# A change to a kernel

A Trainium2 kernel in raw Bass. Each change is traced through the code before it is run; then its result is given, and at the end why.

## The inputs

From the reference program:

~~~python
kernel_name = 'mk_adaln_d1_jaxref_r8_4522d5'
~~~

The reference program's inputs, by name, type and shape:

~~~text
L0_attn_x: float32 [4, 512, 128]
L0_attn_Wq: float32 [128, 128]
L0_attn_bq: float32 [128]
L0_attn_Wk: float32 [128, 128]
L0_attn_bk: float32 [128]
L0_attn_Wv: float32 [128, 128]
L0_attn_bv: float32 [128]
L0_attn_Wo: float32 [128, 128]
L0_attn_bo: float32 [128]
L0_attn_gamma: float32 [128]
L0_attn_beta: float32 [128]
L0_ffn_gate_w: float32 [128, 8]
L0_ffn_gate_b: float32 [8]
L0_ffn_w1: float32 [8, 128, 512]
L0_ffn_b1: float32 [8, 512]
L0_ffn_w2: float32 [8, 512, 128]
L0_ffn_b2: float32 [8, 128]
L0_ffn_ln_g: float32 [128]
L0_ffn_ln_b: float32 [128]
L0_c: float32 [4, 128]
L0_wmod: float32 [128, 768]
~~~

## The kernel

This version passes the check below. Parts that the changes do not touch are left out, as marked.

~~~python
import math
from contextlib import ExitStack
import concourse.bass as bass
from concourse import mybir
F32 = mybir.dt.float32
F32R = mybir.dt.float32r
ALU = mybir.AluOpType
ACT = mybir.ActivationFunctionType
AX = mybir.AxisListType
P = 128
EPS = 1e-5
TEMP = 0.9
LOWEST = -3.0e38
def ds(i, n=1):
    return bass.ds(i, n)
def build(nc, x, wq, bq, wk, bk, wv, bv, wo, bo, gamma, beta, gate_w, gate_b, w1, b1, w2, b2,
          ln_g, ln_b, c, wmod, out):
    B, T, C = x.shape
    H, DH = 16, C // 16
    E, _, F = w1.shape
    TT = T // P
    NT = B * TT
    QUADS = H // 4
    FC = F // P
    N = B * T
    assert C == P and T == 512 and DH == 8 and FC == 4
    SCALE = float(DH) ** -0.5
    ROW_BQ, ROW_BK, ROW_C, NROWS = E * FC, E * FC + 1, E * FC + 2, E * FC + 2 + B
    Q_PIECE, K_PIECE = (0, 0, 1), (0, 1, 0)
    MAX_ROW = 3 * DH
    Q_ROWS = MAX_ROW + 2
    K_ROWS = P // 4
    ONE = 1
    FILLS = [[(0, 3, 0)], [(1, 3, 0)], [(0, 2, 0), (0, 0, 384)], [(1, 2, 0), (1, 0, 384)],
             [(2, 3, 0)], [(3, 3, 0)], [(2, 2, 0), (2, 0, 384)], [(3, 2, 0), (3, 0, 384)],
             [(0, 1, 0), (2, 1, 256)], [(1, 1, 0), (3, 1, 256)]]
    NFILL = len(FILLS)
    AFTER = []
# ... lines 39 to 45 stand in the diff
             [(0, 2, 0), (2, 2, 256), (1, 2, 512), (3, 2, 768)]]
    NU = len(UNITS)
    PLACE = {(h, ch): u * 1024 + col for u, parts in enumerate(UNITS) for h, ch, col in parts}
    PV_ORDER = [(0, 1), (1, 3), (3, 3), (2, 4)]
    q_rows = nc.dram_tensor("q_rows", [B, H, Q_ROWS, T], F32)
    k_rows = nc.dram_tensor("k_rows", [B, H, K_ROWS, T], F32)
    gates_dram = nc.dram_tensor("gates_dram", [E, N], F32)
# ... lines 53 to 56 left out
    def row(v):
        return v.rearrange("(o n) -> o n", o=1).to_broadcast([P, v.shape[0]])
    with ExitStack() as whole:
# ... lines 60 to 63 left out
        xs = shared("xs", [P, NT, C])
        ident = shared("ident", [P, P])
        cols = shared("cols", [P, NROWS])
        half_neg = shared("half_neg", [P, NT])
        gate_out = shared("gate_out", [P, B, C])
        bias_out = shared("bias_out", [P, B, C])
        h2_hi = shared("h2_hi", [P, N], F32R)
        h2_lo = shared("h2_lo", [P, N], F32R)
        logits = shared("logits", [P, NT, E])
        gate_b_all = shared("gate_b_all", [P, E])
        w1_raw = shared("w1_raw", [P, 2, F])
        w2_raw = shared("w2_raw", [P, 2, FC, C])
        b2_rows = shared("b2_rows", [E, C])
        w_in = sem("w_in")
        go = sem("go")
        def wait_apart(eng, sem_, value):
            if not isinstance(value, int):
                value = eng.to_reg(value)
                eng.wait_ge(go, 1)
            eng.wait_ge(sem_, value)
        with ExitStack() as ctx:
# ... lines 85 to 88 left out
            mask = sb("mask", [P, T])
            rows = sb("rows", [NROWS, P])
            wqs, wks, wvs, wos = (sb(n, [P, C]) for n in ("wqs", "wks", "wvs", "wos"))
            gws = sb("gws", [P, E])
            wmods = sb("wmods", [P, 6 * C])
            bv_all, bo_all, gam_all, bet_all, lng_all, lnb_all = (
                sb(n, [P, C]) for n in ("bv_all", "bo_all", "gam_all", "bet_all", "lng_all", "lnb_all"))
# ... lines 96 to 98 left out
            modc = sb("modc", [P, 4, B])
            gate_mid = sb("gate_mid", [P, B, C])
            bias_mid = sb("bias_mid", [P, B, C])
# ... lines 102 to 118 left out
            probs = sb("probs", [P, 2, NU * 1024])
            clamp = probs[:, 0, 0:8 * B * C].rearrange("p (n b c) -> p n b c", b=B, c=C)
            o_spread = sb("o_spread", [P, QUADS, T])
            k_tail = probs[0:B * H, 1, 0:(K_ROWS - MAX_ROW) * T]
            rec = sb("rec", [P, TT, H])
            o_norm = sb("o_norm", [P, TT, C])
            oT = sb("oT", [P, T])
            ys = sb("ys", [P, TT, C])
            h2 = sb("h2", [P, T])
            S = ps("S", [P, 2, 1024])
            X = ps("X", [P, 2, 512])
            O = ps("O", [P, 512])
            M = ps("M", [P, 512])
            KV = S[:, 1, :].rearrange("p (n c) -> p n c", n=2)
# ... lines 133 to 140 left out
            ident_set, consts_set, mask_set = map(sem, ("ident_set", "consts_set", "mask_set"))
# ... lines 142 to 150 left out
            fill_ps, rowmax, maxT_ps, max_hi, max_lo, max_saved = map(sem, ("fill_ps", "rowmax", "maxT_ps", "max_hi", "max_lo", "max_saved"))
            vpad_set, unit_ps, exps, masked, pv_ps, o_out = map(sem, ("vpad_set", "unit_ps", "exps", "masked", "pv_ps", "o_out"))
            oT1_ps, rec_set, onorm_set, oT2_ps, oT_set, y_ps, y_set = map(sem, ("oT1_ps", "rec_set", "onorm_set", "oT2_ps", "oT_set", "y_ps", "y_set"))
            y_stat, y_aggr, y_var, y_rstd, y_norm, y_gated, xb_set, x1_set = map(sem, ("y_stat", "y_aggr", "y_var", "y_rstd", "y_norm", "y_gated", "xb_set", "x1_set"))
            r_stat, r_aggr, r_var, r_rstd, r_norm, rT_ps = map(sem, ("r_stat", "r_aggr", "r_var", "r_rstd", "r_norm", "rT_ps"))
            h2hi_set, h2_set, h2lo_set, lg_ps, lg_set = map(sem, ("h2hi_set", "h2_set", "h2lo_set", "lg_ps", "lg_set"))
# ... lines 157 to 160 left out
            def _(sp):
                sp.wait_ge(go, 1)
                def load_x(b):
                    if b > 0:
                        sp.wait_ge(x_in, ONE + 16 * b)
                    sp.dma_start(xs[:, TT * b:TT * (b + 1), :], x_v[:, TT * b:TT * (b + 1), :]).then_inc(x_in, 16)
                sp.dma_start(rows[0:E * FC, :], b1.rearrange("e (k f) -> (e k) f", f=P)).then_inc(rows_in, 16)
# ... lines 168 to 180 left out
                def save(b):
                    for done, src, dst, piece in ((q_lo, q_out, q_rows, Q_PIECE), (k_lo, k_out, k_rows, K_PIECE)):
                        sp.wait_ge(done, ONE + b + 1)
                        for r, half in enumerate(piece):
                            sp.dma_start(dst[b, :, DH * r:DH * (r + 1), :], src[:, half, :].bitcast(F32)).then_inc(qk_saved, 16)
                def quad_of(src, b, q):
                    return src[ds(b), 4 * q:4 * q + 4].rearrange("o h r t -> (o h) r t")
                def load_a(b, q):
                    if not (isinstance(b, int) and b == 0 and q < 2):
                        wait_apart(sp, fill_ps, NFILL * (QUADS * b + q - 1))
# ... lines 191 to 194 left out
                def load_b(b, nxt, q):
                    if not (isinstance(b, int) and b == 0):
                        wait_apart(sp, unit_ps, NU * (QUADS * (b - 1) + q + 1))
# ... lines 198 to 204 left out
                    wait_apart(sp, max_lo, QUADS * b + q + 1)
# ... lines 206 to 220 left out
                for dst, src in ((bo_all, row(bo)), (gate_b_all, row(gate_b)), (wos, wo), (gws, gate_w), (b2_rows, b2)):
# ... lines 222 to 229 left out
                with sp.Fori(1, B - 1) as b:
# ... lines 231 to 235 left out
            def _(pool):
                pool.memset(ident[:], 0.0).then_inc(ident_set, 1)
# ... lines 238 to 241 left out
                pool.affine_select(out=ident[:], in_=ident[:], compare_op=ALU.not_equal, fill=1.0, base=0,
                                   pattern=[[-1, P]], channel_multiplier=1).then_inc(ident_set, 1)
# ... lines 244 to 246 left out
                pool.affine_select(out=mask[:, T - P:T], in_=mask[:, T - P:T], compare_op=ALU.is_ge, fill=LOWEST, base=0,
                                   pattern=[[-1, P]], channel_multiplier=1).then_inc(mask_set, 1)
                pool.wait_ge(consts_set, 1)
                def inv_sqrt(var, done, b):
                    pool.wait_ge(var, b + 1)
                    pool.tensor_tensor(rstd[:], vare[:], half_neg[:, 0:TT], ALU.pow).then_inc(done, 1)
                inv_sqrt(x_var, x_rstd, 0)
                pool.memset(qb[:].bitcast(F32), 0.0).then_inc(qb_zero, 1)
                with pool.Fori(1, B) as b:
                    inv_sqrt(x_var, x_rstd, b)
# ... lines 257 to 289 stand in the diff
                pe.wait_ge(ident_set, 2)
                pe.wait_ge(rows_in, 64)
                pe.transpose(M[:, 0:NROWS], rows[:], ident[0:NROWS, 0:NROWS]).then_inc(cols_ps, 1)
                pe.wait_ge(sil_step, 4)
                pe.wait_ge(mod_in, 16)
                for n, j in enumerate((0, 1, 3, 4)):
                    mm = pe.matmul(O[:, n * B:(n + 1) * B], wmods[:, j * C:(j + 1) * C], silu[:], start=True, stop=True)
                mm.then_inc(mod_ps, 1)
# ... lines 298 to 300 left out
                def turn_x(b):
                    pe.wait_ge(x_norm, ONE + TT * b + TT)
                    pe.wait_ge(hT_set, ONE + b)
                    if b >= 3:
                        pe.wait_ge(max_lo, b - 2)
                    for t in range(TT):
                        mm = pe.transpose(M[:, t * P:(t + 1) * P], norm[:, t, :], ident[:])
                    mm.then_inc(xT_ps, 1)
                def project_qk(b):
                    pe.wait_ge(hT_set, ONE + b + 1)
                    pe.wait_ge(q_lo, ONE + b)
                    pe.matmul(O[:], wqs[:], hT[:], start=True, stop=True).then_inc(q_ps, 1)
                    pe.wait_ge(k_lo, ONE + b)
                    pe.matmul(KV[:, 0, :], wks[:], hT[:], start=True, stop=True).then_inc(k_ps, 1)
                def project_v(b):
                    pe.wait_ge(v_set, ONE + b)
                    for t in range(TT):
                        mm = pe.matmul(KV[:, 1, t * C:(t + 1) * C], hT[:, t * P:(t + 1) * P], wvs[:], start=True, stop=True)
                    mm.then_inc(v_ps, 1)
                def rowmax_fill(b, q, f):
                    if f == 0:
                        pe.wait_ge(a_in[q % 2], 80 * (2 * b + q // 2 + 1))
                    if isinstance(b, int) and b == 0:
                        before = NFILL * q + f - FIRST_BANKS
                        if before >= 0:
                            pe.wait_ge(rowmax, NMAX * (before // NFILL) + AFTER[before % NFILL])
                        if NFILL * q + f == 2:
                            pe.wait_ge(clamped, 8)
                    else:
                        before = AFTER[f - 2] if f >= 2 else AFTER[f - 2] - NMAX
                        pe.wait_ge(rowmax, NMAX * (QUADS * b + q) + before)
                    for head, tile, col in FILLS[f]:
                        mm = pe.matmul(fill_bank(b, q, f)[:, col:col + P * (tile + 1)], qa[:, q % 2, head, tile * P:(tile + 1) * P],
                                       ka[:, q % 2, 0:P * (tile + 1)], start=True, stop=True, skip_group_check=True)
                    mm.then_inc(fill_ps, 1)
                def max_turn(b, q):
                    pe.wait_ge(rowmax, NMAX * (QUADS * b + q + 1))
# ... lines 338 to 347 stand in the diff
                        pe.wait_ge(b_in[q], 80 * (b + 1))
                    pe.wait_ge(exps, ONE + NU * QUADS * b + max(NU * q + u - 1, 0))
                    slot = (NU * q + u) % 2
                    for head, ch, col in UNITS[u]:
                        mm = pe.matmul(S[:, slot, col:col + T - P * ch], kb[:, q, ch * P:(ch + 1) * P],
                                       qb[:, q, head, ch * P:T], start=True, stop=True, skip_group_check=True)
                    mm.then_inc(unit_ps, 1)
                def values(b, q, n):
                    ch, unit = PV_ORDER[n]
# ... lines 357 to 363 stand in the diff
                        at = PLACE[j, ch]
                        mm = pe.matmul(O[32 * j:32 * j + 32, ch * P:T], v_pad[:, ch, 4 * q + j, :],
                                       probs[:, q % 2, at:at + T - P * ch], start=(n == 0), stop=(n == TT - 1),
# ... lines 367 to 424 stand in the diff
                project_qk(0)
                project_v(0)
                turn_x(1)
                for j, bank, done in ((2, 0, gmid_ps), (5, 1, gout_ps)):
                    for b in range(B):
                        mm = pe.matmul(S[:, 0, ds(bank * 512 + b * C, C)], silu_wide[:, b, :], wmods[:, j * C:(j + 1) * C],
                                       start=True, stop=True)
                    mm.then_inc(done, 1)
                project_qk(1)
                project_v(1)
                for q in range(QUADS):
                    for f in range(NFILL):
                        rowmax_fill(0, q, f)
                        if f == 5 and q >= 1:
                            max_turn(0, q - 1)
# ... lines 440 to 444 left out
                            project_v(q + 1)
                max_turn(0, QUADS - 1)
                pe.wait_ge(q_lo, ONE + B)
                pe.wait_ge(k_lo, ONE + B)
                pe.wait_ge(v_set, ONE + B)
# ... lines 450 to 460 stand in the diff
                act.wait_ge(cols_ps, 1)
                act.activation(cols[:], M[:, 0:NROWS], ACT.Copy).then_inc(cols_set, 1)
                act.wait_ge(cols_set, 1)
                act.activation(sil[:, 0, :], cols[:, ROW_C:ROW_C + B], ACT.Exp, scale=-1.0).then_inc(sil_exp, 1)
                with act.Fori(0, B) as b:
# ... lines 466 to 468 left out
                    act.activation(hT[:], M[:], ACT.Identity, scale=modc[:, 1, ds(b)], bias=modc[:, 0, ds(b)]).then_inc(hT_set, 1)
                    act.wait_ge(qk_saved, ONE + 96 * b)
                    act.wait_ge(q_ps, b + 1)
                    act.activation(q_out[:, 0, :], O[:], ACT.Identity, bias=cols[:, ROW_BQ:ROW_BQ + 1]).then_inc(q_hi, 1)
                    act.wait_ge(k_ps, b + 1)
                    act.activation(k_out[:, 0, :], KV[:, 0, :], ACT.Identity, bias=cols[:, ROW_BK:ROW_BK + 1]).then_inc(k_hi, 1)
                def o_copy(b, q):
                    act.wait_ge(pv_ps, ONE + QUADS * b + q + 1)
# ... lines 477 to 486 stand in the diff
                        for u in range(NU):
# ... lines 488 to 510 stand in the diff
                dve.memset(k_tail[:, 0:2 * T], 1.0).then_inc(tail_set, 1)
                dve.memset(k_tail[:, 2 * T:], 0.0).then_inc(tail_set, 1)
                def layer_stats(src, stat, aggr, var, b):
                    for t in range(TT):
                        dve.bn_stats(stats[:, t, :], src(t)).then_inc(stat, 1)
# ... lines 516 to 519 left out
                    dve.tensor_scalar(vare[:], mv[:, :, 1], EPS, None, ALU.add).then_inc(var, 1)
                def normalise(src, dst, rs, done, b):
                    dve.wait_ge(rs, b + 1)
                    for t in range(TT):
                        dve.tensor_scalar(dst[:, t, :], src(t), mv[:, t, 0:1], rstd[:, t:t + 1],
                                          ALU.subtract, ALU.mult).then_inc(done, 1)
                def tile_of_x(b):
                    return lambda t: xs[:, ds(TT * b + t), :].rearrange("p o c -> p (o c)")
# ... lines 528 to 531 left out
                def project_low(b):
                    dve.wait_ge(q_hi, b + 1)
                    dve.scalar_tensor_tensor(out=q_out[:, 1, :], in0=O[:], scalar=cols[:, ROW_BQ:ROW_BQ + 1],
                                             in1=q_out[:, 0, :].bitcast(F32), op0=ALU.add, op1=ALU.subtract).then_inc(q_lo, 1)
                    dve.wait_ge(k_hi, b + 1)
                    dve.scalar_tensor_tensor(out=k_out[:, 1, :], in0=KV[:, 0, :], scalar=cols[:, ROW_BK:ROW_BK + 1],
                                             in1=k_out[:, 0, :].bitcast(F32), op0=ALU.add, op1=ALU.subtract).then_inc(k_lo, 1)
                def project_value(b):
                    dve.wait_ge(v_ps, ONE + b + 1)
                    dve.wait_ge(bcast_in, 80)
                    dve.tensor_tensor(v_all[:, b, :, :], KV[:, 1, :].rearrange("p (t c) -> p t c", c=C),
                                      bv_all[:].unsqueeze(1).to_broadcast([P, TT, C]), ALU.add).then_inc(v_set, 1)
# ... lines 544 to 548 left out
                dve.tensor_scalar(sil[:, 1, :], sil[:, 0, :], 1.0, None, ALU.add).then_inc(sil_step, 1)
                dve.wait_ge(sil_step, 1)
                dve.reciprocal(sil[:, 2, :], sil[:, 1, :]).then_inc(sil_step, 1)
                dve.wait_ge(sil_step, 2)
                dve.tensor_tensor(silu[:], cols[:, ROW_C:ROW_C + B], sil[:, 2, :], ALU.mult).then_inc(sil_step, 1)
                dve.wait_ge(sil_step, 3)
                dve.tensor_copy(silu_wide[:], silu[:].unsqueeze(2).to_broadcast([P, B, P])).then_inc(sil_step, 1)
                normalise_x(0)
                dve.wait_ge(mod_ps, 1)
                mods = O[:, 0:4 * B].rearrange("p (n b) -> p n b", b=B)
                dve.tensor_copy(modc[:, 0:4:2, :], mods[:, 0:4:2, :]).then_inc(modc_set, 1)
                dve.tensor_scalar(modc[:, 1:4:2, :], mods[:, 1:4:2, :], 1.0, None, ALU.add).then_inc(modc_set, 1)
# ... lines 561 to 566 left out
                for n, (done, bank, wt, bs, g_dst, b_dst) in enumerate((
                        (gmid_ps, 0, gam_all, bet_all, gate_mid, bias_mid),
                        (gout_ps, 1, lng_all, lnb_all, gate_out, bias_out))):
                    g = S[:, 0, bank * 512:bank * 512 + 512].rearrange("p (b c) -> p b c", c=C)
                    dve.wait_ge(done, 1)
                    twice, sign, size, signed = (clamp[:, 4 * n + k] for k in range(4))
                    dve.tensor_scalar(twice, g, 0.0, 2.0, ALU.is_ge, ALU.mult).then_inc(clamped, 1)
                    dve.wait_ge(clamped, 4 * n + 1)
                    dve.tensor_scalar(sign, twice, -1.0, None, ALU.add).then_inc(clamped, 1)
                    dve.scalar_tensor_tensor(out=size, in0=twice, scalar=-1.0, in1=g, op0=ALU.add, op1=ALU.mult).then_inc(clamped, 1)
                    dve.wait_ge(clamped, 4 * n + 3)
                    dve.scalar_tensor_tensor(out=signed, in0=size, scalar=0.25, in1=sign, op0=ALU.max, op1=ALU.mult).then_inc(clamped, 1)
                    dve.wait_ge(clamped, 4 * n + 4)
                    dve.tensor_tensor(g_dst[:], signed, wt[:].unsqueeze(1).to_broadcast([P, B, C]), ALU.mult).then_inc(modrow_set, 1)
                    dve.tensor_tensor(b_dst[:], signed, bs[:].unsqueeze(1).to_broadcast([P, B, C]), ALU.mult).then_inc(modrow_set, 1)
                project_low(1)
                project_value(1)
                def max_fill(b, q, f):
                    wait_apart(dve, fill_ps, NFILL * (QUADS * b + q) + f + 1)
                    k = AFTER[f] - len(FILLS[f])
                    for n, (head, tile, col) in enumerate(FILLS[f]):
                        if not (isinstance(b, int) and b == 0 and q == 0 and k + n < 2):
                            wait_apart(dve, rowmax, NMAX * (QUADS * b + q) + k + n - 1)
                        width = P * (tile + 1)
                        at = TT * (4 * q + head) + tile
                        dve.tensor_tensor_reduce(out=junk[:, (k + n) % 2, 0:width], in0=fill_bank(b, q, f)[:, col:col + width],
                                                 in1=mask[:, T - width:T], scale=1.0, scalar=LOWEST, op0=ALU.add,
                                                 op1=ALU.max, accum_out=maxes[:, at:at + 1]).then_inc(rowmax, 1)
                def max_split(b, q):
                    dve.wait_ge(maxT_ps, QUADS * b + q + 1)
                    dve.wait_ge(max_saved, ONE + 32 * QUADS * b)
                    turned = M[0:4 * TT, 0:P]
                    dve.tensor_scalar(max_out[:, q, 0, :], turned, -1.0, None, ALU.mult).then_inc(max_hi, 1)
# ... lines 600 to 655 stand in the diff
                for q in range(QUADS):
                    for f in range(NFILL):
                        max_fill(0, q, f)
                        if f == 5 and q >= 1:
                            max_split(0, q - 1)
                        if f == 4 and q + 2 < B:
                            normalise_x(q + 2)
                        if f == 6 and q + 3 < B:
                            x_stats(q + 3)
                        if f == 2 and 0 < q < B - 1:
                            project_low(q + 1)
                        if f == 3 and 0 < q < B - 1:
                            project_value(q + 1)
# ... lines 669 to 678 stand in the diff
            def ps(name, shape):
                return ctx.enter_context(nc.psum_tensor(name, shape, F32))
            HALF = N // 2
            UE = 2 * FC
            LAG = 3
# ... lines 684 to 686 left out
            w2_hi = sb("w2_hi", [P, 2, FC, C], F32R)
            w2_lo = sb("w2_lo", [P, 2, FC, C], F32R)
# ... lines 689 to 694 left out
            order = sb("order", [P, E])
            euler = sb("euler", [P, NT])
            top = sb("top", [P, 9, NT])
            pick = sb("pick", [P, 6, NT, E])
            gates = sb("gates", [P, NT, E])
            gates_turned = sb("gates_turned", [NT * E, P])
            gatesT = sb("gatesT", [E, N])
# ... lines 702 to 705 left out
            outs = sb("outs", [P, B, TT, C])
            H1 = ps("H1", [P, 2, HALF])
            Y = ps("Y", [P, 2, HALF])
# ... lines 709 to 718 left out
            def _(sp):
# ... lines 720 to 722 left out
                def load_row(e, slot):
                    sp.dma_start(gate_row[:, slot, :], gates_dram[ds(e)].to_broadcast([P, N])).then_inc(row_in[slot], 16)
# ... lines 725 to 727 left out
                with sp.Fori(0, E // 2 - 1) as i:
                    sp.wait_ge(w_lo, 4 * i + 4)
                    sp.dma_start(w1_raw[:], w1_v[:, ds(2 * i + 2, 2), :]).then_inc(w_in, 16)
                    sp.dma_start(w2_raw[:], w2_v[:, ds(2 * i + 2, 2), :, :]).then_inc(w_in, 16)
# ... lines 732 to 739 left out
            def _(pool):
                for e in range(E):
                    pool.memset(order[:, e:e + 1], float(E - e)).then_inc(order_set, 1)
                pool.memset(euler[:], math.e).then_inc(order_set, 1)
                pool.wait_ge(order_set, E + 1)
                pool.wait_ge(below_set, 1)
                pool.tensor_tensor(top[:, 5], euler[:], top[:, 4], ALU.pow).then_inc(below_exp, 1)
                for b in range(B):
                    v = xs[:, b * TT:(b + 1) * TT, :]
                    pool.tensor_tensor(v, v, bias_out[:, b:b + 1, :].to_broadcast([P, TT, C]), ALU.add).then_inc(xo_set, 1)
                def add(e, half):
# ... lines 751 to 756 left out
                    else:
                        pool.tensor_tensor(a, a, gated[:, half, :], ALU.add).then_inc(acc_done, 1)
# ... lines 759 to 767 left out
            def _(pe):
                def first(i, u):
# ... lines 770 to 777 left out
                    for tb in range(2):
                        cols_ = slice(half * HALF + tb * 512, half * HALF + (tb + 1) * 512)
                        for n, (w, h) in enumerate(((w1_hi, h2_hi), (w1_hi, h2_lo), (w1_lo, h2_hi))):
                            mm = pe.matmul(H1[:, u % 2, tb * 512:(tb + 1) * 512], w[:, e, k * P:(k + 1) * P], h[:, cols_],
                                           start=(n == 0), stop=(n == 2))
                    mm.then_inc(h_ps, 1)
                def second(i, u):
# ... lines 785 to 792 left out
                    for tb in range(2):
                        for n, (w, h) in enumerate(((w2_hi, act_hi), (w2_hi, act_lo), (w2_lo, act_hi))):
                            mm = pe.matmul(Y[:, half, tb * 512:(tb + 1) * 512], w[:, e, k, :],
                                           h[:, u % SLOTS, tb * 512:(tb + 1) * 512],
                                           start=(k == 0 and n == 0), stop=(k == FC - 1 and n == 2), skip_group_check=True)
                    mm.then_inc(mm2, 1)
                for u in range(LAG):
                    first(0, u)
                for u in range(2 * UE):
                    if u == FC - 1:
                        pe.wait_ge(gates_set, 1)
                        pe.transpose(Y[:, 1, 0:P], gates[:].rearrange("p t e -> p (t e)"), ident[:]).then_inc(gT_ps, 1)
# ... lines 805 to 813 left out
                def turn_out(b):
                    if b % 2 == 0:
                        pe.wait_ge(acc_done, 2 * E - 3 + b // 2)
                    pe.wait_ge(gate_done, 2 * E - 2 + b + 1)
                    if b == 0:
                        pe.wait_ge(gatesT_in, 16)
                    for t in range(TT):
# ... lines 821 to 824 left out
                        mm = pe.matmul(o, gatesT[:, at:at + P], b2_rows[:], start=False, stop=True)
                    mm.then_inc(outT_ps, 1)
# ... lines 827 to 836 left out
            def _(act):
                def gelu(i, u):
                    e, half, k = u // UE, u // FC % 2, u % FC
                    n = 2 * UE * i + u
                    bias = cols[:, ds(2 * FC * i + FC * e + k)]
# ... lines 842 to 844 left out
                    act.activation(act_full[:, u % 2, :], H1[:, u % 2, :], ACT.Gelu, bias=bias).then_inc(gelu_full, 1)
                    if not (isinstance(i, int) and n < SLOTS):
                        wait_apart(act, mm2, n - SLOTS + 1)
                    act.activation(act_hi[:, u % SLOTS, :], H1[:, u % 2, :], ACT.Gelu, bias=bias).then_inc(gelu_hi, 1)
# ... lines 849 to 854 left out
            def _(dve):
# ... lines 856 to 882 left out
                def gates_first():
                    then(dve.tensor_scalar(lg, logits[:], 1.0 / TEMP, None, ALU.mult))
                    then(dve.tensor_reduce(first_, lg, AX.X, ALU.max))
                    dve.wait_ge(order_set, E)
# ... lines 887 to 892 left out
                def gates_shares():
# ... lines 894 to 899 left out
                    dve.tensor_tensor(gates[:], gate1, tmp, ALU.add).then_inc(gates_set, 1)
# ... lines 901 to 911 left out
                def gate(i, g):
# ... lines 913 to 918 left out
                    dve.tensor_tensor(gated[:, half, :], Y[:, half, :], gate_row[:, e, half * HALF:(half + 1) * HALF],
                                      ALU.mult).then_inc(gate_done, 1)
# ... lines 921 to 939 left out
                def gate_batch(b):
                    dve.wait_ge(mm2, 2 * UE * (E // 2) - (FC if b < 2 else 0))
                    if b == 0:
                        dve.wait_ge(row_in[1], 16 * (E // 2))
                    if b % 2 == 0:
                        dve.wait_ge(acc_done, 2 * E - 3 + b // 2)
                    half, at = b // 2, (b % 2) * 512
                    dve.tensor_tensor(gated[:, half, at:at + 512], Y[:, half, at:at + 512],
                                      gate_row[:, 1, b * 512:(b + 1) * 512], ALU.mult).then_inc(gate_done, 1)
# ... lines 949 to 953 left out
                def out_stats(b):
# ... lines 955 to 961 left out
                    dve.tensor_scalar(vare[:], mv[:, :, 1], EPS, None, ALU.add).then_inc(f_var, 1)
                def y_of(b):
                    return Y[:, b // 2, (b % 2) * 512:(b % 2 + 1) * 512].rearrange("p (t c) -> p t c", c=C)
                def out_norm(b):
                    o = outs[:, b]
                    for t in range(TT):
                        dve.scalar_tensor_tensor(out=o[:, t, :], in0=y_of(b)[:, t, :], scalar=mv[:, t, 0:1], in1=gate_out[:, b, :],
                                                 op0=ALU.subtract, op1=ALU.mult).then_inc(f_gated, 1)
# ... lines 970 to 1000 left out
~~~

## The check

Each version is built for the chip and then run in the instruction-level simulator with its race detector on. The run must end, and the outputs must be finite and agree with the reference within bounds. A version can fail by a data race, a semaphore race, a deadlock, NaN or inf, wrong values, a read of memory that it has not written, or a refusal by the build. The simulator fills memory that was never written with NaN and refuses most reads of bytes that still belong to an earlier tile. The race detector takes semaphore waits and drains, with what follows from them, as order. Queue order serves between TensorE's matmuls and transposes, except in the row-tile case below; on another engine it does not order a compute instruction's write after an earlier compute instruction's read, whatever the distance. It also counts as data races, when nothing orders them, two engines on one PSUM bank and 32-partition quadrant, reads included; two matmuls from different row tiles of one tiling mode into one bank and quadrant; and two Pool instructions in which different Q7 cores both read or both write the same 16 partitions, the cores being counted from each operand's start partition. A wait on an engine's compute instruction covers its earlier compute instructions. Most reads of SBUF or PSUM bytes last written under another tensor's name are refused, padding included.

## Change 1, to the kernel above

~~~diff
--- before.py
+++ after.py
@@ -39,7 +39,7 @@
     for f in range(NFILL):
         AFTER.append((AFTER[-1] if AFTER else 0) + len(FILLS[f]))
     NMAX = AFTER[-1]
-    DURING = [((QUADS - 1) * NFILL * (n + 1) + QUADS * NFILL - 1) // (QUADS * NFILL) for n in range(QUADS * NFILL)]
+    TURNS, SPLITS = [11, 21, 32], [12, 22, 33]
     UNITS = [[(0, 0, 0), (1, 0, 512)], [(2, 0, 0), (3, 0, 512)],
              [(0, 3, 0), (0, 1, 128), (1, 3, 512), (1, 1, 640)],
              [(2, 3, 0), (2, 1, 128), (3, 3, 512), (3, 1, 640)],
@@ -257,33 +257,42 @@
                 pool.memset(v_pad[:], 0.0).then_inc(consts_set, 1)
                 pool.wait_ge(consts_set, 2)
                 pool.memset(v_pad[:, :, :, DH:DH + 1], 1.0).then_inc(consts_set, 1)
-                def attend(b):
+                def select(b, q, u):
+                    wait_apart(pool, exps, ONE + NU * (QUADS * b + q) + u + 1)
+                    if u < 2:
+                        v = probs[:, q % 2, ds(u * 1024, 1024)].rearrange("p (h c) -> p h c", h=2)[:, :, 0:P]
+                        pattern = [[0, 2], [1, P]]
+                    elif u < 4:
+                        v = probs[:, q % 2, ds(u * 1024, 1024)].rearrange("p (h c) -> p h c", h=2)[:, :, 0:2 * P]
+                        pattern = [[0, 2], [0, 2], [1, P]]
+                    else:
+                        v = probs[:, q % 2, ds(u * 1024, 1024)].rearrange("p (h c) -> p h c", h=4)[:, :, 0:P]
+                        pattern = [[0, 4], [1, P]]
+                    pool.affine_select(out=v, in_=v, compare_op=ALU.is_ge, fill=0.0, base=0,
+                                       pattern=pattern, channel_multiplier=-1).then_inc(masked, 1)
+                def residual(b):
+                    pool.tensor_tensor(xs[:, ds(TT * b, TT), :], xs[:, ds(TT * b, TT), :],
+                                       bias_mid[:, ds(b), :].to_broadcast([P, TT, C]), ALU.add).then_inc(xb_set, 1)
+                def body(b, prev):
                     for q in range(QUADS):
                         for u in range(NU):
-                            wait_apart(pool, exps, ONE + NU * (QUADS * b + q) + u + 1)
-                            if u < 2:
-                                v = probs[:, q % 2, ds(u * 1024, 1024)].rearrange("p (h c) -> p h c", h=2)[:, :, 0:P]
-                                pattern = [[0, 2], [1, P]]
-                            elif u < 4:
-                                v = probs[:, q % 2, ds(u * 1024, 1024)].rearrange("p (h c) -> p h c", h=2)[:, :, 0:2 * P]
-                                pattern = [[0, 2], [0, 2], [1, P]]
-                            else:
-                                v = probs[:, q % 2, ds(u * 1024, 1024)].rearrange("p (h c) -> p h c", h=4)[:, :, 0:P]
-                                pattern = [[0, 4], [1, P]]
-                            pool.affine_select(out=v, in_=v, compare_op=ALU.is_ge, fill=0.0, base=0,
-                                               pattern=pattern, channel_multiplier=-1).then_inc(masked, 1)
-                def finish(b):
-                    pool.tensor_tensor(xs[:, ds(TT * b, TT), :], xs[:, ds(TT * b, TT), :],
-                                       bias_mid[:, ds(b), :].to_broadcast([P, TT, C]), ALU.add).then_inc(xb_set, 1)
-                    inv_sqrt(y_var, y_rstd, b)
-                    inv_sqrt(r_var, r_rstd, b)
+                            select(b, q, u)
+                            if prev is not None:
+                                if (q, u) == (0, 4):
+                                    residual(prev)
+                                if (q, u) == (1, 3):
+                                    inv_sqrt(y_var, y_rstd, prev)
+                                if (q, u) == (2, 2):
+                                    inv_sqrt(r_var, r_rstd, prev)
                 pool.wait_ge(modrow_set, 4)
                 pool.wait_ge(x_norm, ONE + NT)
-                with pool.Fori(0, B - 1) as b:
-                    attend(b)
-                    finish(b)
-                attend(B - 1)
-                finish(B - 1)
+                body(0, None)
+                with pool.Fori(1, B - 1) as b:
+                    body(b, b - 1)
+                body(B - 1, B - 2)
+                residual(B - 1)
+                inv_sqrt(y_var, y_rstd, B - 1)
+                inv_sqrt(r_var, r_rstd, B - 1)
             @block.tensor
             def _(pe):
                 pe.wait_ge(go, 1)
@@ -338,10 +347,17 @@
                     pe.wait_ge(max_lo, QUADS * b + q)
                     if isinstance(b, int) and b == 0:
                         pe.wait_ge(hT_set, ONE + min(q + 3, B))
-                    else:
-                        ended = b if q == QUADS - 1 else b - 1
-                        pe.wait_ge(h2hi_set, ONE + ended)
-                        pe.wait_ge(h2_set, ONE + ended)
+                    elif not (isinstance(b, int) and b == 1):
+                        ended = b - 2
+                        if q == 0:
+                            pe.wait_ge(oT_set, ended + 1)
+                        elif q == 1:
+                            pe.wait_ge(y_set, ended + 1)
+                        elif q == 2:
+                            pe.wait_ge(h2hi_set, ONE + ended + 1)
+                            pe.wait_ge(h2_set, ONE + ended + 1)
+                        else:
+                            pe.wait_ge(lg_set, ONE + ended + 1)
                     pe.transpose(M[0:4 * TT, 0:P], maxes[:, 4 * TT * q:4 * TT * (q + 1)], ident[:]).then_inc(maxT_ps, 1)
                 def scores(b, q, u):
                     if u == 0:
@@ -357,7 +373,6 @@
                     if n == 0:
                         if q == 0:
                             pe.wait_ge(vpad_set, b + 1)
-                            pe.wait_ge(lg_set, ONE + b)
                         pe.wait_ge(o_out, ONE + QUADS * b + q)
                     pe.wait_ge(masked, NU * (QUADS * b + q) + unit + 1)
                     for j in range(4):
@@ -367,58 +382,72 @@
                                        tile_position=(0, 32 * j), skip_group_check=True)
                     if n == TT - 1:
                         mm.then_inc(pv_ps, 1)
-                def attend(b, nxt):
+                def end_heads(b, t, nxt):
+                    if t == 0:
+                        pe.wait_ge(o_out, ONE + QUADS * b + QUADS)
+                        if isinstance(b, int) and b == B - 1:
+                            pe.wait_ge(lg_set, ONE + b)
+                        else:
+                            pe.wait_ge(max_lo, QUADS * (b + 2))
+                    else:
+                        pe.wait_ge(onorm_set, TT * b + t)
                     for q in range(QUADS):
-                        for s in range(NFILL):
-                            if s % 2 == 0:
-                                scores(b, q, s // 2)
-                            if nxt is not None:
-                                n = DURING[NFILL * q + s]
-                                for m in range(DURING[NFILL * q + s - 1] if q + s else 0, n):
-                                    rowmax_fill(nxt, m // NFILL, m % NFILL)
-                                    if m % NFILL == 1 and m > NFILL:
-                                        max_turn(nxt, m // NFILL - 1)
-                            if s % 2 == 1 and s < 9 and q >= 1:
-                                values(b, q - 1, s // 2)
-                    for n in range(TT):
-                        values(b, QUADS - 1, n)
-                    if nxt is not None:
-                        max_turn(nxt, QUADS - 2)
-                def finish(b, nxt):
-                    def fills(*fs):
-                        if nxt is not None:
-                            for f in fs:
-                                rowmax_fill(nxt, QUADS - 1, f)
-                    fills(0, 1)
-                    pe.wait_ge(o_out, ONE + QUADS * b + QUADS)
-                    if nxt is not None:
-                        pe.wait_ge(max_lo, QUADS * nxt + QUADS - 1)
-                    for t in range(TT):
-                        bank = (M, O)[t % 2]
-                        if t >= 2:
-                            pe.wait_ge(onorm_set, TT * b + t - 1)
-                        for q in range(QUADS):
-                            mm = pe.transpose(bank[:, q * P:(q + 1) * P], o_spread[:, q, t * P:(t + 1) * P], ident[:])
-                        mm.then_inc(oT1_ps, 1)
-                    for t in range(TT):
-                        pe.wait_ge(onorm_set, TT * b + max(t, 2) + 1)
+                        mm = pe.transpose(M[:, q * P:(q + 1) * P], o_spread[:, q, t * P:(t + 1) * P], ident[:])
+                    mm.then_inc(oT1_ps, 1)
+                def end_turn(b):
+                    pe.wait_ge(onorm_set, TT * b + TT)
+                    for t in range(TT):
                         mm = pe.transpose(M[:, t * P:(t + 1) * P], o_norm[:, t, :], ident[:])
                     mm.then_inc(oT2_ps, 1)
-                    fills(2)
+                def end_project(b, nxt):
                     pe.wait_ge(oT_set, b + 1)
-                    for t in range(TT):
-                        mm = pe.matmul(O[:, t * C:(t + 1) * C], oT[:, t * P:(t + 1) * P], wos[:], start=True, stop=True)
+                    if nxt is not None:
+                        pe.wait_ge(max_lo, QUADS * nxt + 1)
+                    for t in range(TT):
+                        mm = pe.matmul(M[:, t * C:(t + 1) * C], oT[:, t * P:(t + 1) * P], wos[:], start=True, stop=True)
                     mm.then_inc(y_ps, 1)
-                    fills(3, 4, 5, 6, 7, 8)
+                def end_turn_x(b, nxt):
+                    if nxt is not None:
+                        pe.wait_ge(max_lo, QUADS * nxt + 2)
                     for t in range(TT):
                         pe.wait_ge(r_norm, TT * b + t + 1)
                         mm = pe.transpose(M[:, t * P:(t + 1) * P], norm[:, t, :], ident[:])
                     mm.then_inc(rT_ps, 1)
-                    fills(9)
+                def end_logits(b, nxt):
                     pe.wait_ge(h2_set, ONE + b + 1)
-                    for t in range(TT):
-                        mm = pe.matmul(O[:, t * E:(t + 1) * E], h2[:, t * P:(t + 1) * P], gws[:], start=True, stop=True)
+                    pe.wait_ge(h2hi_set, ONE + b + 1)
+                    if nxt is not None:
+                        pe.wait_ge(max_lo, QUADS * nxt + 3)
+                    for t in range(TT):
+                        mm = pe.matmul(M[:, t * E:(t + 1) * E], h2[:, t * P:(t + 1) * P], gws[:], start=True, stop=True)
                     mm.then_inc(lg_ps, 1)
+                def end_step(b, s, nxt):
+                    if s in (0, 2, 4, 6):
+                        end_heads(b, s // 2, nxt)
+                    elif s == 8:
+                        end_turn(b)
+                    elif s == 14:
+                        end_project(b, nxt)
+                    elif s == 28:
+                        end_turn_x(b, nxt)
+                    elif s == 35:
+                        end_logits(b, nxt)
+                def body(b, prev, nxt):
+                    for q in range(QUADS):
+                        for f in range(NFILL):
+                            s = NFILL * q + f
+                            if f % 2 == 0:
+                                scores(b, q, f // 2)
+                            if nxt is not None:
+                                rowmax_fill(nxt, q, f)
+                                if s in TURNS:
+                                    max_turn(nxt, TURNS.index(s))
+                            if prev is not None:
+                                end_step(prev, s, nxt)
+                            if f % 2 == 1 and f < 9 and q >= 1:
+                                values(b, q - 1, f // 2)
+                    for n in range(TT):
+                        values(b, QUADS - 1, n)
                     if nxt is not None:
                         max_turn(nxt, QUADS - 1)
                 turn_x(0)
@@ -450,11 +479,12 @@
                 pe.wait_ge(rowmax, NMAX * QUADS)
                 pe.wait_ge(consts_set, 3)
                 pe.wait_ge(late_in, 80)
-                with pe.Fori(0, B - 1) as b:
-                    attend(b, b + 1)
-                    finish(b, b + 1)
-                attend(B - 1, None)
-                finish(B - 1, None)
+                body(0, None, 1)
+                with pe.Fori(1, B - 1) as b:
+                    body(b, b - 1, b + 1)
+                body(B - 1, B - 2, None)
+                for s in range(QUADS * NFILL):
+                    end_step(B - 1, s, None)
             @block.scalar
             def _(act):
                 act.wait_ge(go, 1)
@@ -477,10 +507,19 @@
                     if q == 0:
                         act.wait_ge(oT1_ps, ONE + TT * b)
                     act.activation(o_spread[:, q, :], O[:], ACT.Copy).then_inc(o_out, 1)
-                def attend(b):
+                def spread_v(b):
                     wait_apart(act, pv_ps, ONE + QUADS * b)
                     act.activation(v_pad[:, :, :, 0:DH], v_all[:, ds(b), :, :].rearrange("p o t (h i) -> p (o t) h i", i=DH),
                                    ACT.Copy).then_inc(vpad_set, 1)
+                def end_turn(b):
+                    act.wait_ge(oT2_ps, ONE + b + 1)
+                    act.wait_ge(y_ps, ONE + b)
+                    act.activation(oT[:], M[:], ACT.Copy).then_inc(oT_set, 1)
+                def end_h2(b):
+                    wait_apart(act, rT_ps, b + 1)
+                    act.activation(h2_hi[:, ds(T * b, T)], M[:], ACT.Identity, scale=modc[:, 3, ds(b)],
+                                   bias=modc[:, 2, ds(b)]).then_inc(h2hi_set, 1)
+                def body(b, prev):
                     for q in range(QUADS):
                         if q >= 2:
                             act.wait_ge(pv_ps, ONE + QUADS * b + q - 1)
@@ -488,23 +527,23 @@
                             act.wait_ge(unit_ps, NU * (QUADS * b + q) + u + 1)
                             act.activation(probs[:, q % 2, u * 1024:(u + 1) * 1024], S[:, (NU * q + u) % 2, :],
                                            ACT.Exp, scale=SCALE).then_inc(exps, 1)
+                            if (q, u) == (0, 1):
+                                spread_v(b)
+                            if (q, u) == (1, 0) and prev is not None:
+                                end_turn(prev)
+                            if (q, u) == (2, 4) and prev is not None:
+                                end_h2(prev)
                         if q >= 1:
                             o_copy(b, q - 1)
                     o_copy(b, QUADS - 1)
-                def finish(b):
-                    act.wait_ge(oT2_ps, ONE + b + 1)
-                    act.wait_ge(y_ps, ONE + b)
-                    act.activation(oT[:], M[:], ACT.Copy).then_inc(oT_set, 1)
-                    wait_apart(act, rT_ps, b + 1)
-                    act.activation(h2_hi[:, ds(T * b, T)], M[:], ACT.Identity, scale=modc[:, 3, ds(b)],
-                                   bias=modc[:, 2, ds(b)]).then_inc(h2hi_set, 1)
                 act.wait_ge(v_set, ONE + B)
                 act.wait_ge(consts_set, 3)
-                with act.Fori(0, B - 1) as b:
-                    attend(b)
-                    finish(b)
-                attend(B - 1)
-                finish(B - 1)
+                body(0, None)
+                with act.Fori(1, B - 1) as b:
+                    body(b, b - 1)
+                body(B - 1, B - 2)
+                end_turn(B - 1)
+                end_h2(B - 1)
             @block.vector
             def _(dve):
                 dve.wait_ge(go, 1)
@@ -600,56 +639,62 @@
                     dve.wait_ge(max_hi, QUADS * b + q + 1)
                     dve.scalar_tensor_tensor(out=max_out[:, q, 1, :], in0=turned, scalar=-1.0, in1=max_out[:, q, 0, :].bitcast(F32),
                                              op0=ALU.mult, op1=ALU.subtract).then_inc(max_lo, 1)
-                def row_maxima(b, quads):
-                    for q in range(quads):
-                        for f in range(NFILL):
-                            max_fill(b, q, f)
-                            if f == 1 and q >= 1:
-                                max_split(b, q - 1)
-                    max_split(b, quads - 1)
-                def finish(b, nxt):
-                    def fills(*fs):
-                        if nxt is not None:
-                            for f in fs:
-                                max_fill(nxt, QUADS - 1, f)
-                    fills(0)
-                    for t in range(TT):
-                        dve.wait_ge(oT1_ps, ONE + TT * b + t + 1)
-                        o = (M, O)[t % 2][:].rearrange("p (h i) -> p h i", i=32)
-                        dve.reciprocal(rec[:, t, :], o[:, :, DH]).then_inc(rec_set, 1)
-                        dve.wait_ge(rec_set, TT * b + t + 1)
-                        dve.wait_ge(oT2_ps, ONE + b)
-                        dve.tensor_tensor(o_norm[:, t, :].rearrange("p (h i) -> p h i", i=DH), o[:, :, 0:DH],
-                                          rec[:, t, :].unsqueeze(2).to_broadcast([P, H, DH]), ALU.mult).then_inc(onorm_set, 1)
-                    fills(1)
+                def end_divide(b, t):
+                    dve.wait_ge(oT1_ps, ONE + TT * b + t + 1)
+                    o = M[:].rearrange("p (h i) -> p h i", i=32)
+                    dve.reciprocal(rec[:, t, :], o[:, :, DH]).then_inc(rec_set, 1)
+                    dve.wait_ge(rec_set, TT * b + t + 1)
+                    dve.wait_ge(oT2_ps, ONE + b)
+                    dve.tensor_tensor(o_norm[:, t, :].rearrange("p (h i) -> p h i", i=DH), o[:, :, 0:DH],
+                                      rec[:, t, :].unsqueeze(2).to_broadcast([P, H, DH]), ALU.mult).then_inc(onorm_set, 1)
+                def end_bias(b):
                     dve.wait_ge(y_ps, ONE + b + 1)
-                    dve.tensor_tensor(ys[:], O[:].rearrange("p (t c) -> p t c", c=C),
+                    dve.tensor_tensor(ys[:], M[:].rearrange("p (t c) -> p t c", c=C),
                                       bo_all[:].unsqueeze(1).to_broadcast([P, TT, C]), ALU.add).then_inc(y_set, 1)
+                def end_stats_y(b):
                     wait_apart(dve, y_set, b + 1)
                     layer_stats(lambda t: ys[:, t, :], y_stat, y_aggr, y_var, b)
-                    fills(2, 3)
+                def end_norm_y(b):
                     normalise(lambda t: ys[:, t, :], norm, y_rstd, y_norm, b)
                     dve.wait_ge(y_norm, TT * b + TT)
                     dve.tensor_tensor(ys[:], norm[:], gate_mid[:, ds(b), :].to_broadcast([P, TT, C]), ALU.mult).then_inc(y_gated, 1)
+                def end_residual(b):
                     dve.wait_ge(y_gated, b + 1)
                     dve.wait_ge(xb_set, b + 1)
                     x1 = xs[:, ds(TT * b, TT), :]
                     dve.tensor_tensor(x1, x1, ys[:], ALU.add).then_inc(x1_set, 1)
+                def end_stats_x(b):
                     wait_apart(dve, x1_set, b + 1)
                     layer_stats(tile_of_x(b), r_stat, r_aggr, r_var, b)
-                    fills(4, 5)
+                def end_norm_x(b):
                     normalise(tile_of_x(b), norm, r_rstd, r_norm, b)
-                    fills(6, 7, 8)
+                def end_h2(b):
                     dve.wait_ge(rT_ps, b + 1)
                     dve.wait_ge(h2hi_set, ONE + b + 1)
                     dve.wait_ge(lg_ps, ONE + b)
                     dve.tensor_scalar(h2[:], M[:], modc[:, 3, ds(b)], modc[:, 2, ds(b)], ALU.mult, ALU.add).then_inc(h2_set, 1)
+                def end_h2_low(b):
                     dve.wait_ge(h2_set, ONE + b + 1)
                     dve.tensor_tensor(h2_lo[:, ds(T * b, T)], h2[:], h2_hi[:, ds(T * b, T)].bitcast(F32), ALU.subtract).then_inc(h2lo_set, 1)
-                    fills(9)
+                def end_logits(b):
                     dve.wait_ge(lg_ps, ONE + b + 1)
-                    dve.tensor_tensor(logits[:, ds(TT * b, TT), :], O[:, 0:TT * E].rearrange("p (t e) -> p t e", e=E),
+                    dve.tensor_tensor(logits[:, ds(TT * b, TT), :], M[:, 0:TT * E].rearrange("p (t e) -> p t e", e=E),
                                       gate_b_all[:].unsqueeze(1).to_broadcast([P, TT, E]), ALU.add).then_inc(lg_set, 1)
+                END_STEPS = {15: end_bias, 16: end_stats_y, 19: end_norm_y, 20: end_residual, 21: end_stats_x,
+                             26: end_norm_x, 30: end_h2, 31: end_h2_low, 37: end_logits}
+                def end_step(b, s):
+                    if s in (1, 3, 5, 7):
+                        end_divide(b, s // 2)
+                    elif s in END_STEPS:
+                        END_STEPS[s](b)
+                def body(prev, nxt):
+                    for s in range(QUADS * NFILL):
+                        if nxt is not None:
+                            max_fill(nxt, s // NFILL, s % NFILL)
+                        if prev is not None:
+                            end_step(prev, s)
+                        if nxt is not None and s in SPLITS:
+                            max_split(nxt, SPLITS.index(s))
                     if nxt is not None:
                         max_split(nxt, QUADS - 1)
                 dve.wait_ge(mask_set, 2)
@@ -669,10 +714,12 @@
                 max_split(0, QUADS - 1)
                 dve.wait_ge(modrow_set, 4)
                 dve.wait_ge(late_in, 80)
-                with dve.Fori(0, B - 1) as b:
-                    row_maxima(b + 1, QUADS - 1)
-                    finish(b, b + 1)
-                finish(B - 1, None)
+                body(None, 1)
+                with dve.Fori(1, B - 1) as b:
+                    body(b - 1, b + 1)
+                body(B - 2, None)
+                for s in range(QUADS * NFILL):
+                    end_step(B - 1, s)
         with ExitStack() as ctx:
             def sb(name, shape, dt=F32):
                 return ctx.enter_context(nc.sbuf_tensor(name, shape, dt))
~~~

### Trace

1. Hunks in order.
- Constants: DURING goes; TURNS [11,21,32] and SPLITS [12,22,33] come in.
- Pool: `attend`/`finish` become `select`, `residual`, `body(b, prev)`. Block b-1's residual and two inv_sqrt sit at (0,4), (1,3), (2,2) of block b (xs, rstd, masked, xb_set).
- PE max_turn: new waits on oT_set, y_set, h2hi_set/h2_set, lg_set, guarding bank M.
- PE values: the lg_set wait goes.
- PE end: block b-1's head turns, projection, x turn and logits are placed at s=0,2,4,6,8,14,28,35 and all use M; O is left to values.
- PE loops: body(0), Fori 1..B-2, body(B-1), tail.
- ACT: spread_v moves to (0,1), end_turn to (1,0), end_h2 to (2,4).
- DVE: divides at s=1,3,5,7, other end steps at 15 to 37, splits at 12,22,33 and after the loop.

2. Trip counts. `gates_turned` of [NT*E, P], transposed from a 128-row tile, together with the 1024-column halves, fits B=4. PE runs body(0,None,1), (1,0,2), (2,1,3), (3,2,None), then the tail for 3. DVE runs body(None,1), (0,2), (1,3), (2,None), tail 3. ACT and Pool run (0,None), (1,0), (2,1), (3,2), tail 3. The engines agree.

3. M in a middle trip, PE body(2,1,3). Is M free for heads t=0? It waits `max_lo, QUADS * (b + 2)` = 12 with b=1, and max_split(2,3) ended the previous DVE body with that twelfth increment, after logits of 0. For t=1..3, `onorm_set, TT * b + t` follows the DVE read of the previous t. end_turn at s=8 waits onorm_set 8, so divide 3 has read M.

4. max_turn(3,0) at s=11: `ended = b - 2` = 1, and it waits oT_set 2, which is the ACT copy of M for block 1. ACT issues that after exp (1,0), fed by scores at s=10, already issued. Project at s=14 waits `max_lo` 13, DVE's split at s=12. max_turn(3,1) at s=21 waits y_set 2, the read at DVE s=15. Each writer stands behind the last reader.

5. Turn x at s=28 waits max_lo 14 (split at s=22) and r_norm. ACT reads M and increments h2hi_set; DVE waits `h2hi_set, ONE + b + 1` before its own read, so ACT and DVE never share the bank unordered. max_turn(3,2) at s=32 waits both. Logits at s=35 wait max_lo 15 (split at s=33); max_turn(3,3) waits lg_set for block 1, read at DVE s=37.

6. The ends. For nxt=1 the new waits are skipped, but prev is None, so only maxima use M and `max_lo, QUADS * b + q` orders them. For body(3,2,None): heads wait max_lo 16; project waits oT_set; turn x waits r_norm, a DVE increment after end_bias, so M has been read; logits wait h2_set and h2hi_set. The tail's heads take the branch `lg_set, ONE + b` = ONE+3, logits of block 2.

7. Does a cycle arise? PE fill s waits only for maxima of s-2. At PE s=2 the divide of DVE s=1 needs fill 1 and the turn of s=0, both issued. DVE s=19 needs y_rstd: Pool gives it after select (1,3), which needs scores at s=16, and after y_var from DVE s=16. DVE s=26 needs r_rstd: Pool (2,2), scores s=24, r_var from s=21. PE s=28 waits r_norm from DVE s=26; scores (2,4) precede it in that step. ACT end_h2 after exp (2,4) waits rT_ps, then DVE s=30 follows; PE s=32 needs only that and maxima through 29. No engine waits for a later step of its own.

8. ACT and values. o_copy(2,0) follows all exps of q=1 and waits oT1_ps ONE+8, the four head turns of block 1 from s=0..6. values(2,1) at s=21 waits o_out. ACT q=2 waits pv_ps for quad 0, ended at s=17, whose masks come from Pool units up to (0,4), before any inv_sqrt. These chains run forward.

9. Loads. Lines 191-194 and 198-220 are left out, so the place of each load of qa against its max_lo wait is not shown. Could quad 3's load sit behind max_lo of quad 2, now reached after fill 30? In the first phase, fill (0,3,0) already precedes max_turn(0,2) at f==5, so that order is workable for block 0 at least. Printed waits fit: load_b(3,0) needs unit_ps of (2,0), s=8, and max_lo at s=12; load_a(3,3) needs fills through s=19 and is used at s=30. max_split(3,0) needs max_saved for all of block 2, whose last piece follows the previous DVE body. No printed line closes a cycle.

10. O without lg_set. y and logits no longer touch O: `M[:, t * C...` and `M[:, t * E...`. The only O users left in this part are values and o_copy, tied by pv_ps and o_out. Nothing now clears the written bits of a half-summed quadrant.

11. v_pad. spread_v waits `pv_ps, ONE + QUADS * b`, so block b-1's reads are complete; values waits `vpad_set, b + 1`.

12. SBUF reuse on DVE, where a write after an own read needs a wait.
- rec: divide of b waits oT1_ps, whose PE heads waited max_lo or lg_set, later than the old read.
- ys: end_bias waits y_ps, behind oT_set and onorm_set, later than block b-1's residual.
- norm: y's normalise of b follows the rT_ps wait of b-1 at s=30; x's normalise follows the y_gated wait.
- mv: stats_x follows the y_norm wait; the next stats_y is behind r_norm through rT_ps.
- h2: reads by end_h2_low(2) precede end_h2(3), which waits rT_ps, behind r_norm of block 3, a later DVE increment.
- maxes: max_split(b,q) waited maxT_ps before the next block overwrites quad q.

13. Pool and xs. residual(prev) writes slice prev after `x_norm, ONE + NT`; DVE waits xb_set before adding. rstd is rewritten only behind y_var or r_var, increments DVE issues after its earlier reads. probs slots: select stays behind exps, and ACT's reuse stays behind pv_ps. Operands are SBUF only, so Pool never meets PSUM.

14. Legality and names. New names are defined before use; end_step passes matching arguments; symbolic `b - 2` has the form of `b - 1` in load_b. Shapes are the old ones with M in place of O, each within one 2 KiB bank. As the Trainium skill's PSUM page says, a start matmul clears bits and not data, and nothing accumulates in M across steps. wait_apart is kept where it stood.

15. Weighing: no fault was found. The riskiest access is the single bank M, shared by PE, ACT and DVE with the maxima turns threaded between the end steps; the oT_set, y_set, h2_set and lg_set waits in max_turn and the max_lo waits in the end steps close it. The remaining doubt is the hidden load order of step 9. The forecast is a pass.

Verdict before the run: it passes the check (chance of passing: 86 in 100).

### Result

The version passed the check.

## Why change 1 passed

A near version failed with a data race:

~~~text
PsumBankConflict: PSUM bank conflict (core 0): PE WRITE(M) and the earlier DVE READ(M) both use PSUM bank 7, partitions 0-31, and nothing orders them: the earlier instruction is DVE instruction #749 and engine PE is only synchronized with DVE instructions through #747.
Prior Instruction I-3759 : DVE TensorTensor wait:S[lg_ps]>=4 out=[dt.float32@logits_set+64:[[128, 128], [1, 32]]] in=[dt.float32@M_set:[[512, 128], [1, 32]], dt.float32@gate_b_all_set:[[8, 128], [0, 4], [1, 8]]] op=AluOpType.add  update:S[lg_set]++1
[cut]
~~~

From that version to this one:

~~~diff
--- before.py
+++ after.py
@@ -386,5 +386,7 @@
                     if t == 0:
                         pe.wait_ge(o_out, ONE + QUADS * b + QUADS)
-                        if nxt is not None or isinstance(b, int) and b == B - 2:
+                        if isinstance(b, int) and b == B - 1:
+                            pe.wait_ge(lg_set, ONE + b)
+                        else:
                             pe.wait_ge(max_lo, QUADS * (b + 2))
                     else:
~~~

Every end step on PE now writes the single PSUM bank M, logits included, so the riskiest place is the tail. There `end_step(B - 1, s, None)` runs with no maxima turns between block 2's logits and block 3's first head turns.

In the loop and in the last body, block b's heads wait `pe.wait_ge(max_lo, QUADS * (b + 2))`: 12 for b=1, 16 for b=2. DVE makes that increment at the end of its previous body, after the preceding block's `end_logits`. For b=3 no such split exists. The line that serves instead is `pe.wait_ge(lg_set, ONE + b)`, value 4 since ONE is 1, which block 2's logits raise.

Besides `o_out`, the near version's first head turns wait for `max_lo` only `if nxt is not None or isinstance(b, int) and b == B - 2`. With b=3 and nxt None they wait for neither `max_lo` nor `lg_set`. Its message names the DVE TensorTensor with `wait:S[lg_ps]>=4`, writing at `logits_set+64`: ONE+3 and TT*2*E = 64, so block 2's `end_logits`. The PE write is printed only as `WRITE(M)`; it is likely the tail's first head transpose.

The rule comes from the check: two engines on one bank and quadrant need an order, reads included. The PSUM page of the Trainium skill states the same hazard for the hardware. A chip run is not run.

The trace in hindsight. The forecast was right. Step 6 decided it: the tail's heads take `lg_set, ONE + b`, the very wait the near version lacks there.

Step 7, "PE fill s waits only for maxima of s-2": false, since at f == 0 `rowmax_fill` also waits `a_in`. Step 7, "PE s=32 needs only that and maxima through 29": false, since fill 32 waits for the maximum of fill 30, scores wait `exps`, and the turn waits `max_lo` 14. No cycle follows. Step 13, "rstd is rewritten only behind y_var or r_var": false, since `inv_sqrt(x_var, x_rstd, b)` writes it earlier.

Step 9, "198-220 are left out": false for line 205, since `wait_apart(sp, max_lo, QUADS * b + q + 1)` is printed. The rest of step 9 rested on left-out load lines; the pass settles that order in the simulator.

To carry over. When a change puts several steps of a block into one PSUM bank and orders them through waits on interleaved work, check the last block, where that work is missing, for its own wait on the bank's last reader.
